# A change to a kernel

A Trainium2 kernel in Tile for eight cores. Each change is traced through the code before it is run; then its result is given, and at the end why.

## The inputs

From the reference program:

~~~python
kernel_name = 'mk_sandwich_d1_jaxref_r4_3a0c24'
~~~

The reference program's inputs, by name, type and shape, before any split over the cores:

~~~text
L0_attn_x: bfloat16 [16, 1024, 256]
L0_attn_Wq: bfloat16 [256, 256]
L0_attn_Wk: bfloat16 [256, 256]
L0_attn_Wv: bfloat16 [256, 256]
L0_attn_Wo: bfloat16 [256, 256]
L0_attn_lambda_q1: bfloat16 [8]
L0_attn_lambda_k1: bfloat16 [8]
L0_attn_lambda_q2: bfloat16 [8]
L0_attn_lambda_k2: bfloat16 [8]
L0_attn_subln_g: bfloat16 [16]
L0_ffn_gate_w: bfloat16 [32, 256]
L0_ffn_gate_b: bfloat16 [32]
L0_ffn_w1: bfloat16 [32, 257, 1024]
L0_ffn_w2: bfloat16 [32, 1025, 256]
~~~

## The kernel

This version passes the check below.

~~~python
import math
import ml_dtypes
import numpy as np
import concourse.bass as bass
import concourse.tile as tile
from concourse import mybir
from concourse.kernels.custom_comms.mesh import tile_mesh_einops_device
BF = mybir.dt.bfloat16
F32 = mybir.dt.float32
F16 = mybir.dt.float16
I16 = mybir.dt.int16
ACT = mybir.ActivationFunctionType
ALU = mybir.AluOpType
AX = mybir.AxisListType
GROUPS = [list(range(8))]
S = 1024
NT = 8
D = 256
LAMBDA_INIT = 0.8 - 0.6 * math.exp(-0.3 * 12)
EPS = 1e-5
SC = 128.0 * math.log2(math.e)
EXP_BIAS = float(round(127 * 128 - 128 * math.log2(1.5 * 1.0009)))
DVE_STEPS = (1, 6, 9, 14)
FREQ = np.array([1.0, 10.0, 100.0, float.fromhex("0x1.f40002p+9")], np.float32)
SAFE = 60.0
def input_shard_spec():
    ax = ("core_a", "core_b", "hbm")
    return {
        "L0_attn_x": (ax, None, None),
        "L0_ffn_w1": (ax, None, None),
        "L0_ffn_w2": (ax, None, None),
    }
def rope_tables():
    p = np.arange(128)
    col = np.arange(S)
    tok = (col % 128) * 8 + col // 128
    ang = (tok.astype(np.float32)[None, :] * FREQ[(p % 8) // 2][:, None]).astype(np.float32)
    ang = ang.astype(np.float64)
    return np.cos(ang).astype(np.float16), np.sin(ang).astype(np.float16)
def kernel(tc: tile.TileContext, ins: dict, outs: list) -> None:
    from contextlib import ExitStack
    with ExitStack() as ctx:
        _kernel(ctx, tc, ins, outs)
def _kernel(ctx, tc, ins, outs):
    nc = tc.nc
    V, A, G, PE = nc.vector, nc.scalar, nc.gpsimd, nc.tensor
    x_in = ins["L0_attn_x"]
    w1_in, w2_in = ins["L0_ffn_w1"], ins["L0_ffn_w2"]
    out = outs[0]
    const = ctx.enter_context(tc.sbuf_pool(name="const", bufs=1))
    pb = ctx.enter_context(tc.sbuf_pool(name="pb", bufs=2))
    pp = ctx.enter_context(tc.sbuf_pool(name="pp", bufs=11))
    wk = ctx.enter_context(tc.sbuf_pool(name="wk", bufs=2))
    ps_sc = ctx.enter_context(tc.psum_pool(name="ps_sc", bufs=3))
    ps_acc = ctx.enter_context(tc.psum_pool(name="ps_acc", bufs=1))
    ps_m = ctx.enter_context(tc.psum_pool(name="ps_m", bufs=1))
    def inline(arr, name):
        return nc.inline_tensor(np.ascontiguousarray(arr), name=name)
    xs = [pb.tile([128, NT, D], BF, name="xt") for _ in range(2)]
    xv = [x_in[b, :, :].rearrange("(p t) d -> p t d", p=128) for b in range(2)]
    for h in range(4):
        nc.sync.dma_start(out=xs[0][:, 2 * h : 2 * h + 2], in_=xv[0][:, 2 * h : 2 * h + 2])
    wq = {}
    ident = const.tile([128, 128], BF, name="ident")
    for nm in ("Wk", "Wq", "Wv", "Wo"):
        w = const.tile([128, 2, D], BF, name="w_" + nm)
        nc.scalar.dma_start(out=w[:], in_=ins["L0_attn_" + nm][:, :].rearrange("(k p) n -> p k n", p=128))
        wq[nm] = w
        if nm == "Wk":
            nc.scalar.dma_start(out=ident[:], in_=inline(np.eye(128).astype(ml_dtypes.bfloat16), "c_ident")[:, :])
    cos_np, sin_np = rope_tables()
    cosT = const.tile([128, S], F16, name="cosT")
    sinT = const.tile([128, S], F16, name="sinT")
    nc.sync.dma_start(out=cosT[:], in_=inline(cos_np, "c_cos")[:, :])
    nc.sync.dma_start(out=sinT[:], in_=inline(sin_np, "c_sin")[:, :])
    p_ = np.arange(128)
    misc_np = np.zeros((128, 8), np.float32)
    for j in range(4):
        misc_np[:, j] = np.where((p_ % 32) // 8 == j, SC / math.sqrt(8.0), 0.0)
    cmisc = const.tile([128, 8], F32, name="cmisc")
    nc.sync.dma_start(out=cmisc[:], in_=inline(misc_np, "c_misc")[:, :])
    oneh_np = np.zeros((4, 4, 32), np.float32)
    for a in range(4):
        oneh_np[a, a, :] = 1.0
    oneh = const.tile([4, 4, 32], BF, name="oneh")
    nc.sync.dma_start(out=oneh[:], in_=inline(oneh_np.astype(ml_dtypes.bfloat16), "c_oneh")[:, :, :])
    blk = const.tile([128, 16], BF, name="blk")
    blk_np = (p_[:, None] // 8 == np.arange(16)[None, :]).astype(ml_dtypes.bfloat16)
    nc.sync.dma_start(out=blk[:], in_=inline(blk_np, "c_blk")[:, :])
    mhalf = const.tile([128, 16], F32, name="mhalf")
    V.memset(mhalf[:], -0.5)
    lamv = const.tile([128, 4, 8], BF, name="lamv")
    for i, nm in enumerate(("lambda_q1", "lambda_k1", "lambda_q2", "lambda_k2")):
        nc.sync.dma_start(out=lamv[:, i, :], in_=ins["L0_attn_" + nm][:].partition_broadcast(128))
    gsub = const.tile([128, 1], BF, name="gsub")
    for r in range(8):
        nc.gpsimd.dma_start(out=gsub[16 * r : 16 * r + 16, :], in_=ins["L0_attn_subln_g"][:].unsqueeze(1))
    gw = const.tile([32, D], BF, name="gw")
    nc.sync.dma_start(out=gw[:], in_=ins["L0_ffn_gate_w"][:, :])
    gb = const.tile([32, 1], BF, name="gb")
    nc.sync.dma_start(out=gb[:], in_=ins["L0_ffn_gate_b"][:].unsqueeze(1))
    gbf = const.tile([32, 1], F32, name="gbf")
    V.tensor_copy(gbf[:], gb[:])
    w1s = const.tile([128, 4, 2, 1024], BF, name="w1s")
    w2s = const.tile([128, 4, 8, D], BF, name="w2s")
    b1s = const.tile([4, 1024], BF, name="b1s")
    b2s = const.tile([4, D], BF, name="b2s")
    def load_ffn(after):
        for a in range(4):
            V.tensor_copy(w1s[0:1, a, 0, 0:1], after)
            V.tensor_copy(w2s[0:1, a, 0, 0:1], after)
            nc.sync.dma_start(out=w1s[:, a], in_=w1_in[a, 0:256, :].rearrange("(k p) h -> p k h", p=128))
            nc.sync.dma_start(out=w2s[:, a], in_=w2_in[a, 0:1024, :].rearrange("(k p) h -> p k h", p=128))
        nc.sync.dma_start(out=b1s[:], in_=w1_in[:, 256, :])
        nc.sync.dma_start(out=b2s[:], in_=w2_in[:, 1024, :])
    wr = {}
    for nm in ("Wq", "Wk"):
        w = const.tile([128, 2, D], BF, name="wr_" + nm)
        V.tensor_scalar_mul(w[:, :, 0::2], wq[nm][:, :, 1::2], -1.0)
        V.tensor_copy(w[:, :, 1::2], wq[nm][:, :, 0::2])
        wr[nm] = w
    st_ = {"wide": True, "now": 0}
    def mt(shape, dtype, name):
        if st_["wide"]:
            return ps_sc.tile(shape, dtype, name=name, tag="sc")
        return ps_m.tile(shape, dtype, name=name, tag="m")
    late = {}
    def setup_late():
        gs = const.tile([128, 1], F32, name="gs")
        V.tensor_scalar_mul(gs[:], gsub[:], 1.0 - LAMBDA_INIT)
        wo = const.tile([128, 2, D], BF, name="wo")
        V.tensor_scalar_mul(wo[:], wq["Wo"][:], gs[:])
        lp = const.tile([128, 2, 8], F32, name="lp")
        V.tensor_tensor(lp[:], lamv[:, 0::2, :], lamv[:, 1::2, :], ALU.mult)
        ls = const.tile([128, 2], F32, name="ls")
        V.tensor_reduce(ls[:], lp[:], AX.X, ALU.add)
        le = const.tile([128, 2], F32, name="le")
        A.activation(le[:], ls[:], ACT.Exp)
        nlam = const.tile([128, 1], F32, name="nlam")
        V.tensor_tensor(nlam[:], le[:, 1:2], le[:, 0:1], ALU.subtract)
        V.tensor_scalar_add(nlam[:], nlam[:], -LAMBDA_INIT)
        gwT = const.tile([128, 2, 32], BF, name="gwT")
        gp = mt([128, 2, 32], BF, "gp")
        for k in range(2):
            PE.transpose(gp[:, k, :], gw[:, 128 * k : 128 * k + 128], ident[:32, :32])
        V.tensor_copy(gwT[:], gp[:])
        late.update(wo=wo, nlam=nlam, gwT=gwT)
    def rstd_of(mv, n):
        ve = wk.tile([128, NT], F32, name="ve", bufs=4)
        G.tensor_scalar(ve[:, :n], mv[:, :, 1], EPS, None, ALU.add)
        rs = wk.tile([128, NT], F32, name="rs", bufs=4)
        G.tensor_tensor(rs[:, :n], ve[:, :n], mhalf[:, :n], ALU.pow)
        return rs
    def ln_stats(src, n):
        mv = wk.tile([128, NT, 2], F32, name="mv", bufs=4)
        for t in range(n):
            st = wk.tile([128, 6], F32, name="st", bufs=4)
            V.bn_stats(st[:], src(t))
            V.bn_aggr(mv[:, t, :], st[:])
        return mv[:, :n, :], rstd_of(mv[:, :n, :], n)
    class Batch:
        pass
    HOLD, EVAC, WAIT = -1, -2, -3
    def par(*gens):
        live = [[g, 0] for g in gens]
        while live:
            if st_["wide"]:
                live.append(live.pop(0))
            it = next((it for it in live if it[1] <= st_["now"]), None)
            if it:
                try:
                    n = next(it[0]) or 1
                    while n < 0 and not st_["wide"]:
                        yield n
                        n = next(it[0]) or 1
                    it[1] = st_["now"] + max(n, 1) - 1
                except StopIteration:
                    live.remove(it)
                    continue
            yield
    def prep_ln(B, b):
        xt = xs[b]
        B.xn = pb.tile([128, NT, D], BF, name="xn", tag="xn", bufs=1)
        for h in range(4):
            mv, rs = ln_stats(lambda t: xt[:, 2 * h + t, :], 2)
            yield 2
            for t in range(2):
                eng = G if t and st_["wide"] else V
                eng.tensor_scalar(
                    B.xn[:, 2 * h + t, :], xt[:, 2 * h + t, :], mv[:, t, 0:1], rs[:, t : t + 1], ALU.subtract, ALU.mult
                )
            yield
    def load_x1():
        V.tensor_copy(xs[1][0:1, 0, 0:1], Bs[0].kT[0:1, 0, 0:1])
        nc.sync.dma_start(out=xs[1][:], in_=xv[1])
        yield 4
    def prep_xT(B):
        B.xT = pb.tile([128, 2, S], BF, name="xT", bufs=1)
        for t2 in range(4):
            tp = mt([128, 2, 2, 128], BF, "tp")
            for k in range(2):
                for t in range(2):
                    PE.transpose(tp[:, k, t, :], B.xn[:, 2 * t2 + t, 128 * k : 128 * k + 128], ident[:])
            yield EVAC
            V.tensor_copy(B.xT[:, :, 256 * t2 : 256 * t2 + 256], tp[:].rearrange("p k t c -> p k (t c)"))
            yield
    def prep_qk(B, c):
        if c == 0:
            B.kT = pb.tile([128, 2, S], BF, name="kT")
            B.qm = []
            B.big = pb.tile([128, 2, 2, 4], F32, name="big")
            G.memset(B.big[:], 0.0)
        wide = st_["wide"]
        qc = pb.tile([128, 4, S], BF, name="qm", bufs=4)
        B.qm.append(qc)
        n = 512 if wide else 256
        order = [(nm, h) for nm in ("Wk", "Wq") for h in range(S // n)]
        if wide:
            order = [("Wk", 0), ("Wq", 0), ("Wk", 1), ("Wq", 1)]
        add = V if wide else G
        for nm, h in order:
            sl = slice(n * h, n * h + n)
            ts = []
            pa = mt([128, 2, n], F32, "pa")
            for z, w in ((0, wq[nm]), (1, wr[nm])):
                for k in range(2):
                    PE.matmul(pa[:, z, :], w[:, k, 128 * c : 128 * c + 128], B.xT[:, k, sl], start=(k == 0), stop=(k == 1))
                if z == 0:
                    yield HOLD
            yield EVAC
            for z, tab in ((0, cosT), (1, sinT)):
                t1 = wk.tile([128, n], F32, name="t1", bufs=3)
                V.tensor_tensor(t1[:], pa[:, z, :], tab[:, sl], ALU.mult)
                ts.append(t1)
            if nm == "Wk":
                add.tensor_tensor(B.kT[:, c, sl], ts[0][:], ts[1][:], ALU.add)
            else:
                qT = wk.tile([128, n], BF, name="qT", bufs=2)
                yield
                V.tensor_tensor(qT[:], ts[0][:], ts[1][:], ALU.add)
                V.tensor_reduce(B.big[:, c, 1, h : h + 1], qT[:], AX.X, ALU.max, apply_absolute_value=True)
                for j in range(4):
                    V.tensor_scalar_mul(qc[:, j, sl], qT[:], cmisc[:, j : j + 1])
            yield
    def guard(B):
        for c in range(2):
            V.tensor_reduce(B.big[:, c, 0, 0:1], B.kT[:, c, :], AX.X, ALU.max, apply_absolute_value=True)
            yield
        red = wk.tile([128, 2, 2], F32, name="red", bufs=1)
        V.tensor_reduce(red[:], B.big[:], AX.X, ALU.max)
        pr = wk.tile([128, 2, 128], BF, name="pr", bufs=1)
        for c in range(2):
            V.tensor_tensor(
                pr[:, c, :],
                red[:, c, 0:1].broadcast_to([128, 128]),
                red[:, c, 1:2].broadcast_to([128, 128]),
                ALU.mult,
            )
        yield 2
        pg = mt([128, 2, 16], F32, "pg")
        for c in range(2):
            PE.matmul(pg[:, c, :], pr[:, c, :], blk[:], start=True, stop=True)
        yield EVAC
        mx = wk.tile([128, 1], F32, name="mx", bufs=1)
        V.tensor_reduce(mx[:], pg[:].rearrange("p c g -> p (c g)"), AX.X, ALU.max)
        V.tensor_scalar(mx[:], mx[:], SAFE * math.sqrt(8.0), None, ALU.is_le)
        B.unsafe = pb.tile([128, 1], mybir.dt.int32, name="unsafe")
        V.tensor_scalar(B.unsafe[:], mx[:], 0.5, None, ALU.is_lt)
        yield
    def fallback():
        for B, tag in zip(Bs, ("xn", "xT")):
            B.slow = pb.tile([128, NT, D], BF, name="slow" + tag, tag=tag, bufs=1)
            G.memset(B.slow[:], 0.0)
        either = wk.tile([1, 1], mybir.dt.int32, name="either", bufs=1)
        V.tensor_tensor(either[:], Bs[0].unsafe[0:1, :], Bs[1].unsafe[0:1, :], ALU.max)
        yield 4
        reg = nc.values_load(either[0:1, 0:1], min_val=0, max_val=1)
        yield 2
        with tc.If(reg > 0):
            for B in Bs:
                attention_with_max(B)
        yield
    def attention_with_max(B):
        with tc.For_i(0, 2, 1) as jj:
            with tc.For_i(0, NT, 1) as t:
                for c in range(2):
                    qd = wk.tile([128, 2, 128], BF, name="qd", bufs=1)
                    for jl in range(2):
                        V.tensor_copy(qd[:, jl : jl + 1, :], B.qm[c][:, bass.ds(2 * jj + jl, 1), bass.ds(128 * t, 128)])
                    for i in range(4):
                        vd = wk.tile([128, NT, 17], BF, name="vd", bufs=1)
                        V.tensor_copy(vd[:], B.va[:, :, bass.ds(17 * (8 * c + 2 * i) + 17 * jj, 17)])
                        oo = wk.tile([128, 2, 17], F32, name="oo", bufs=1)
                        for jl in range(2):
                            s = ps_sc.tile([128, 2, 512], F32, name="s", tag="sc")
                            for x in range(2):
                                PE.matmul(
                                    s[:, x, :],
                                    qd[32 * i : 32 * i + 32, jl, :],
                                    B.kT[32 * i : 32 * i + 32, c, 512 * x : 512 * x + 512],
                                    start=True,
                                    stop=True,
                                )
                            nm = wk.tile([128, 1], F32, name="nmx", bufs=1)
                            V.tensor_reduce(nm[:], s[:], AX.XY, ALU.max)
                            V.tensor_scalar_mul(nm[:], nm[:], -1.0 / SC)
                            Ps = wk.tile([128, 2, 512], I16, name="Ps", tag="ex_m", bufs=1)
                            A.activation(Ps[:].bitcast(BF), s[:], ACT.Exp, bias=nm[:], scale=1.0 / SC)
                            Pf = Ps[:].bitcast(BF).rearrange("p a b -> p (a b)")
                            tp = mt([128, NT, 128], BF, "tps")
                            for kt in range(NT):
                                PE.transpose(tp[:, kt, :], Pf[:, 128 * kt : 128 * kt + 128], ident[:])
                            PT = wk.tile([128, 2, 512], I16, name="PT", tag="ex_e", bufs=1)
                            Tf = PT[:].bitcast(BF).rearrange("p a b -> p (a b)")
                            V.tensor_copy(Tf, tp[:].rearrange("p k q -> p (k q)"))
                            po = ps_sc.tile([128, 17], F32, name="pos", tag="sc")
                            for kt in range(NT):
                                PE.matmul(po[:], Tf[:, 128 * kt : 128 * kt + 128], vd[:, kt, :], start=(kt == 0), stop=(kt == NT - 1))
                            V.tensor_copy(oo[:, jl, :], po[:])
                        rc = wk.tile([128, 2], F32, name="rcs", bufs=1)
                        V.reciprocal(rc[:].unsqueeze(2), oo[:, :, 16:17])
                        V.tensor_scalar_mul(rc[:, 1:2], rc[:, 1:2], late["nlam"][:])
                        for jl in range(2):
                            V.tensor_scalar_mul(oo[:, jl, 0:16], oo[:, jl, 0:16], rc[:, jl : jl + 1])
                        V.tensor_tensor(oo[:, 0, 0:16], oo[:, 0, 0:16], oo[:, 1, 0:16], ALU.add)
                        V.tensor_tensor(oo[:, 1, 0:16], oo[:, 0, 0:16], oo[:, 0, 0:16], ALU.mult)
                        ss = wk.tile([128, 1], F32, name="sss", bufs=1)
                        V.tensor_reduce(ss[:], oo[:, 1, 0:16], AX.X, ALU.add)
                        G.tensor_scalar(ss[:], ss[:], 1.0 / 16.0, EPS, ALU.mult, ALU.add)
                        G.tensor_tensor(ss[:], ss[:], mhalf[:, 0:1], ALU.pow)
                        V.tensor_scalar_mul(
                            B.slow[:, bass.ds(t, 1), bass.ds(16 * jj + 16 * (8 * c + 2 * i), 16)],
                            oo[:, 0:1, 0:16],
                            ss[:],
                        )
    def prep_v(B):
        B.va = pb.tile([128, NT, 288], BF, name="va")
        vh = B.va[:, :, 0:272].rearrange("p t (h e) -> p t h e", e=17)
        eng = V if st_["wide"] else G
        eng.memset(vh[:, :, :, 16:17], 1.0)
        eng.memset(B.va[:, :, 272:288], 0.0)
        for t in range(NT):
            pv = mt([128, D], F32, "pv")
            for k in range(2):
                PE.matmul(pv[:], B.xT[:, k, 128 * t : 128 * t + 128], wq["Wv"][:, k, :], start=(k == 0), stop=(k == 1))
            yield EVAC
            V.tensor_copy(vh[:, t, :, 0:16], pv[:].rearrange("p (h e) -> p h e", e=16))
            yield
    def normalise(B, hf, c, jj, oTs):
        T = mt([128, 2, 4, 128], BF, "T")
        for jl in range(2):
            for t in range(4):
                PE.transpose(T[:, jl, t, :], oTs[jl][:, 128 * t : 128 * t + 128], ident[:])
            if jl == 0:
                yield HOLD
        yield EVAC
        Tv = T[:].rearrange("p j t (i e) -> p (j t i) e", i=4)
        rc = wk.tile([128, 32], F32, name="rc")
        V.reciprocal(rc[:].unsqueeze(2), Tv[:, :, 16:17])
        V.tensor_scalar_mul(rc[:, 16:32], rc[:, 16:32], late["nlam"][:])
        o = wk.tile([128, 32, 16], F32, name="o", tag="o")
        V.tensor_tensor(o[:], Tv[:, :, 0:16], rc[:].unsqueeze(2).broadcast_to([128, 32, 16]), ALU.mult)
        a = wk.tile([128, 16, 16], F32, name="a")
        G.tensor_tensor(a[:], o[:, 0:16, :], o[:, 16:32, :], ALU.add)
        sq = o[:, 0:16, :]
        G.tensor_tensor(sq, a[:], a[:], ALU.mult)
        yield 3
        ss = wk.tile([128, 16], F32, name="ss")
        V.tensor_reduce(ss[:], sq, AX.X, ALU.add)
        G.tensor_scalar(ss[:], ss[:], 1.0 / 16.0, EPS, ALU.mult, ALU.add)
        rm = wk.tile([128, 16], F32, name="rm")
        G.tensor_tensor(rm[:], ss[:], mhalf[:], ALU.pow)
        G.tensor_tensor(
            B.anv[:, 4 * hf : 4 * hf + 4, c, :, jj, :],
            a[:].rearrange("p (t i) e -> p t i e", t=4),
            rm[:].rearrange("p (t i) -> p t i", t=4).unsqueeze(3).broadcast_to([128, 4, 4, 16]),
            ALU.mult,
        )
        yield
    def post_alloc(B):
        B.x1 = pb.tile([128, NT, D], F32, name="x1", bufs=1)
        B.xg = pb.tile([128, NT, D], BF, name="xg", bufs=1)
        B.lgs = pb.tile([32, S], F32, name="lgs", bufs=1)
        B.W = pb.tile([32, S], BF, name="W", bufs=1)
    def post(B, b, hf):
        while bk.urgent:
            yield WAIT
        I32 = mybir.dt.int32
        V.copy_predicated(
            B.an[:, 4 * hf : 4 * hf + 4, :].rearrange("p t d -> p (t d)").bitcast(I32),
            B.unsafe[:].broadcast_to([128, 2 * D]),
            B.slow[:, 4 * hf : 4 * hf + 4, :].rearrange("p t d -> p (t d)").bitcast(I32),
        )
        if hf == 0:
            post_alloc(B)
        yield from par(*[post_pair(B, b, 4 * hf + 2 * t2) for t2 in range(2)])
    def normal(dst, src, mv, rs):
        if not st_["wide"]:
            for t in range(2):
                V.tensor_scalar(dst[:, t, :], src[:, t, :], mv[:, t, 0:1], rs[:, t : t + 1], ALU.subtract, ALU.mult)
            return
        nmr = wk.tile([128, 2], F32, name="nmr", bufs=4)
        V.scalar_tensor_tensor(nmr[:], mv[:, :, 0], -1.0, rs[:, :2], ALU.mult, ALU.mult)
        for t in range(2):
            A.activation(dst[:, t, :], src[:, t, :], ACT.Identity, scale=rs[:, t : t + 1], bias=nmr[:, t : t + 1])
    def norm_add(po, dst, other, tmp=None):
        tmp = dst if tmp is None else tmp
        if st_["wide"]:
            mv, rs = ln_stats(lambda t: po[:, t, :], 2)
            yield
            normal(tmp, po, mv, rs)
            yield
            V.tensor_tensor(dst, tmp, other, ALU.add)
        else:
            V.tensor_copy(tmp, po[:])
            mv, rs = ln_stats(lambda t: tmp[:, t, :], 2)
            yield 3
            normal(tmp, tmp, mv, rs)
            G.tensor_tensor(dst, tmp, other, ALU.add)
    def post_pair(B, b, t0):
        tp = mt([128, 2, 2, 128], BF, "tpa")
        for k in range(2):
            for t in range(2):
                PE.transpose(tp[:, k, t, :], B.an[:, t0 + t, 128 * k : 128 * k + 128], ident[:])
        aT = wk.tile([128, 2, 2, 128], BF, name="aT")
        yield EVAC
        V.tensor_copy(aT[:], tp[:])
        yield
        po = mt([128, 2, D], F32, "po")
        for t in range(2):
            for k in range(2):
                PE.matmul(po[:, t, :], aT[:, k, t, :], late["wo"][:, k, :], start=(k == 0), stop=(k == 1))
            if t == 0:
                yield HOLD
        x1 = B.x1[:, t0 : t0 + 2, :]
        yield EVAC
        yield from norm_add(po, x1, xs[b][:, t0 : t0 + 2, :])
        yield 3
        mv, rs = ln_stats(lambda t: x1[:, t, :], 2)
        yield 3
        normal(B.xg[:, t0 : t0 + 2, :], x1, mv, rs)
        yield 2
        tg = mt([128, 2, 2, 128], BF, "tpg")
        for k in range(2):
            for t in range(2):
                PE.transpose(tg[:, k, t, :], B.xg[:, t0 + t, 128 * k : 128 * k + 128], ident[:])
        gT = wk.tile([128, 2, 256], BF, name="gT")
        yield EVAC
        V.tensor_copy(gT[:], tg[:].rearrange("p k t c -> p k (t c)"))
        yield
        pl = mt([32, 256], F32, "pl")
        for k in range(2):
            PE.matmul(pl[:], late["gwT"][:, k, :], gT[:, k, :], start=(k == 0), stop=(k == 1))
        yield EVAC
        V.tensor_scalar(B.lgs[:, 128 * t0 : 128 * t0 + 256], pl[:], gbf[:], None, ALU.add)
        yield
    def moe(B, b):
        bg = pb.tile([32, 2, S], F32, name="bg", tag="qm", bufs=4)
        rep, pe = bg[:, 0, :], bg[:, 1, :]
        lgs = B.lgs[:]
        m8 = wk.tile([32, 8], F32, name="m8")
        V.max(m8[:], lgs)
        V.match_replace(rep, m8[:], lgs, -3.0e38)
        nm = wk.tile([32, 1], F32, name="nm")
        V.tensor_scalar_mul(nm[:], m8[:, 0:1], -1.0)
        ssum = wk.tile([32, 1], F32, name="ssum")
        A.activation(pe, lgs, ACT.Exp, bias=nm[:], accum_out=ssum[:])
        yield 1
        V.tensor_tensor(rep, rep, lgs, ALU.not_equal)
        yield 3
        rsm = wk.tile([32, 1], F32, name="rsm")
        V.reciprocal(rsm[:], ssum[:])
        V.scalar_tensor_tensor(B.W[:], pe, rsm[:], rep, ALU.mult, ALU.mult)
        yield 2
        wt = wk.tile([128, NT, 32], BF, name="wt", bufs=1)
        wp = mt([128, NT, 32], BF, "wp")
        for t in range(NT):
            PE.transpose(wp[:, t, :], B.W[:, 128 * t : 128 * t + 128], ident[:32, :32])
        yield EVAC
        V.tensor_copy(wt[:], wp[:])
        yield
        pm = mt([32, D], F32, "pm")
        for t in range(NT):
            PE.matmul(pm[:], wt[:, t, :], B.xg[:, t, :], start=(t == 0), stop=(t == NT - 1))
            if t % 2 and t < 7:
                yield HOLD
        mg = wk.tile([32, D], BF, name="mg", bufs=1)
        yield EVAC
        V.tensor_copy(mg[:], pm[:])
        mr = wk.tile([32, D], BF, name="mr", bufs=1)
        tile_mesh_einops_device(tc, mr[:], mg[:], rearrange="R (S a) c -> S (R a) c", sizes={"a": 4}, replica_groups=GROUPS)
        yield 5
        mT = wk.tile([128, 2, 4, 32], BF, name="mT", bufs=1)
        G.memset(mT[:], 0.0)
        tp = mt([128, 2, 32], BF, "tpr")
        for k in range(2):
            PE.transpose(tp[:, k, :], mr[:, 128 * k : 128 * k + 128], ident[:32, :32])
        yield EVAC
        V.tensor_copy(mT[:, :, :, 0:8].rearrange("p k a r -> p k r a"), tp[:].rearrange("p k (r a) -> p k r a", a=4))
        yield 2
        hs = wk.tile([128, S], BF, name="hs", bufs=1)
        for q in range(4):
            sl = slice(256 * q, 256 * q + 256)
            ph = mt([128, 256], F32, "ph")
            for k in range(2):
                for a in range(4):
                    PE.matmul(ph[32 * a : 32 * a + 32, :], mT[:, k, a, :], w1s[:, a, k, sl], start=(k == 0), stop=False)
            for a in range(4):
                PE.matmul(ph[32 * a : 32 * a + 32, :], oneh[:, a, :], b1s[:, sl], start=False, stop=True)
            yield EVAC
            V.tensor_copy(hs[:, sl], ph[:])
            yield
        yield 1
        A.activation(hs[:], hs[:], ACT.Gelu)
        yield 3
        hT = wk.tile([128, 8, 128], BF, name="hT", bufs=1)
        for q in range(2):
            th = mt([128, 4, 128], BF, "th")
            for k in range(4):
                PE.transpose(th[:, k, :], hs[:, 128 * (4 * q + k) : 128 * (4 * q + k) + 128], ident[:])
            yield EVAC
            V.tensor_copy(hT[:, 4 * q : 4 * q + 4, :], th[:])
            yield
        yield 1
        po2 = mt([128, D], F32, "po2")
        for k in range(8):
            for a in range(4):
                PE.matmul(po2[32 * a : 32 * a + 32, :], hT[:, k, 32 * a : 32 * a + 32], w2s[:, a, k, :], start=(k == 0), stop=False)
            if k % 2:
                yield HOLD
        for a in range(4):
            PE.matmul(po2[32 * a : 32 * a + 32, :], oneh[:, a, :], b2s[:], start=False, stop=True)
        os_ = wk.tile([128, D], BF, name="os_", bufs=1)
        yield EVAC
        V.tensor_copy(os_[:], po2[:])
        oall = wk.tile([32, D], BF, name="oall", bufs=1)
        with tc.collective(replica_groups=GROUPS, shared_outs=[oall[:]], sems=1) as cc:
            (recv,) = cc.sems
            inc = 0
            for a in range(4):
                inc += cc.remote_dma_broadcast_einops(
                    oall[a::4, :], os_[32 * a : 32 * a + 8, :], remote_sem=recv, rearrange="R S c -> S R c"
                )
            cc.wait_inc(recv, inc, acquire=[oall[:]])
        yield 5
        y = pb.tile([128, NT, D], BF, name="y", tag="xn", bufs=1)
        yield from par(*[final(B, b, y, oall, w) for w in range(2)])
    def final(B, b, y, oall, w):
        for t2 in (w, w + 2):
            po = mt([128, 2, D], F32, "po")
            for t in range(2):
                tt = 2 * t2 + t
                PE.matmul(po[:, t, :], B.W[:, 128 * tt : 128 * tt + 128], oall[:], start=True, stop=True)
            yo = wk.tile([128, 2, D], F32, name="yo")
            yield EVAC
            yield from norm_add(po, y[:, 2 * t2 : 2 * t2 + 2, :], B.x1[:, 2 * t2 : 2 * t2 + 2, :], yo[:])
            emit(b, y, t2)
            yield
    ov = out[:, :, :].rearrange("(r b) (p t) d -> b p r t d", b=2, p=128)
    def emit(b, y, h2):
        tl = slice(2 * h2, 2 * h2 + 2)
        ev = pb.tile([128, 8, 2, D], BF, name="ev", tag="qm", bufs=4)
        tile_mesh_einops_device(
            tc,
            ev[:].rearrange("p r t d -> p r (t d)"),
            y[:, tl].rearrange("p t d -> p (t d)"),
            repeat="R p c -> S p R c",
            replica_groups=GROUPS,
        )
        for r in range(8):
            q = nc.scalar if st_["wide"] and r % 2 else nc.sync
            q.dma_start(out=ov[b, :, r, tl], in_=ev[:, r])
    class Background:
        def __init__(self):
            self.q = []
            self.urgent = []
            self.side = []
            self.ready = {"q": 0, "urgent": 0, "side": 0}
            self.held = None
            self.evac = False
        def start(self):
            if self.held and self.evac:
                self.step()
        def add(self, gen, front=False):
            (self.urgent if front else self.q).append(gen)
        def step(self, names=("urgent", "q", "side")):
            for name in (self.held,) if self.held else names:
                gens = getattr(self, name)
                if self.ready[name] > st_["now"] and not self.held:
                    continue
                while gens:
                    try:
                        n = next(gens[0]) or 1
                    except StopIteration:
                        print("BGDONE", gens[0].gi_code.co_name if hasattr(gens[0],"gi_code") else "", name, len(bk_log))
                        gens.pop(0)
                        self.held = None
                        continue
                    if n == WAIT:
                        break
                    self.held = name if n < 0 else None
                    self.evac = n == EVAC
                    self.ready[name] = st_["now"] + n - 1
                    return
        def drain(self, gen):
            while gen in self.q:
                self.ready = dict.fromkeys(self.ready, 0)
                self.step(("q", "side"))
    bk_log = []
    bk = Background()
    def attention_step_qk(B, n, hf, c, j, kt):
        out_ = []
        scs = [ps_sc.tile([128, 2, 512], F32, name="sc", tag="sc") for _ in range(2)]
        for i in range(4):
            PE.matmul(
                scs[i // 2][:, i % 2, :],
                B.kT[32 * i : 32 * i + 32, c, 128 * kt : 128 * kt + 128],
                B.qm[c][32 * i : 32 * i + 32, j, 512 * hf : 512 * hf + 512],
                start=True,
                stop=True,
            )
        todo = None
        for u, sc in enumerate(scs):
            P = pp.tile([128, 2, 512], BF, name="P")
            if u and n % 16 in DVE_STEPS:
                t = wk.tile([128, 2, 512], I16, name="ex_t", bufs=1)
                V.tensor_scalar(t[:], sc[:], EXP_BIAS, 0.0, ALU.add, ALU.max)
                todo = (P, t)
            else:
                A.activation(P[:], sc[:], ACT.Exp, scale=1.0 / SC)
            out_.append(P)
        return out_, todo
    def exp_dve(P, t):
        m = wk.tile([128, 2, 512], I16, name="ex_m", bufs=1)
        e = wk.tile([128, 2, 512], I16, name="ex_e", bufs=1)
        V.tensor_scalar(m[:], t[:], 0x007F, 0x3F00, ALU.bitwise_and, ALU.bitwise_or)
        V.tensor_scalar(e[:], t[:], 0x7F80, None, ALU.bitwise_and)
        V.tensor_tensor(m[:].bitcast(BF), t[:].bitcast(BF), m[:].bitcast(BF), ALU.mult)
        V.tensor_tensor(P[:], e[:].bitcast(BF), m[:].bitcast(BF), ALU.add)
    def attention_step_pv(B, acc, c, j, kt, Ps):
        for i in range(4):
            H = c * 8 + 2 * i + j // 2
            PE.matmul(
                acc[32 * i : 32 * i + 32, :], B.va[:, kt, 17 * H : 17 * H + 32], Ps[i // 2][:, i % 2, :], start=(kt == 0), stop=(kt == NT - 1)
            )
    def run(gen):
        for _ in gen:
            pass
    Bs = [Batch(), Batch()]
    run(prep_ln(Bs[0], 0))
    run(prep_xT(Bs[0]))
    run(prep_qk(Bs[0], 0))
    run(prep_v(Bs[0]))
    setup_late()
    st_["wide"] = False
    need = {}
    def later(key, *gens):
        need[key] = gens[-1]
        for g in gens:
            bk.add(g)
    def when(ready, gen):
        while not ready():
            yield WAIT
        yield from gen
    def mark(gen, B, name):
        yield from gen
        B.done.add(name)
    for B in Bs:
        B.done = set()
    later((0, 1), mark(prep_qk(Bs[0], 1), Bs[0], "qk"))
    later((1, 0), when(lambda: "ln" in Bs[1].done, prep_xT(Bs[1])), prep_qk(Bs[1], 0), prep_v(Bs[1]))
    later((1, 1), mark(prep_qk(Bs[1], 1), Bs[1], "qk"), when(lambda: all("guard" in B.done for B in Bs), fallback()))
    bk.side += [load_x1(), mark(prep_ln(Bs[1], 1), Bs[1], "ln")]
    bk.side += [when(lambda B=B: "qk" in B.done, mark(guard(B), B, "guard")) for B in Bs]
    steps = [
        (b, hf, c, j, kt)
        for b in range(2)
        for hf in range(2)
        for c in range(2)
        for j in range(4)
        for kt in range(NT)
    ]
    LAG = 4
    with tc.manual_schedule(engines={mybir.EngineType.PE, mybir.EngineType.DVE}):
        pend = []
        oTs = []
        acc = ended = todo = None
        seen = set()
        for n in range(len(steps) + LAG):
            st_["now"] = n
            if ended:
                ended()
                ended = None
            bk_log.append(n)
            bk.start()
            if todo:
                exp_dve(*todo)
                todo = None
            if n < len(steps):
                b, hf, c, j, kt = steps[n]
                if (b, c) in need and (b, c) not in seen:
                    seen.add((b, c))
                    bk.drain(need[(b, c)])
                Ps, todo = attention_step_qk(Bs[b], n, hf, c, j, kt)
                pend.append((steps[n], Ps))
            if n == 8:
                load_ffn(pend[0][1][0][0:1, 0, 0:1])
            if n >= LAG:
                (b, hf, c, j, kt), Ps = pend.pop(0)
                B = Bs[b]
                if kt == 0:
                    acc = ps_acc.tile([128, 512], F32, name="acc")
                    if j == 0 and c == 0 and hf == 0:
                        B.an = pb.tile([128, NT, D], BF, name="an")
                        B.anv = B.an[:].rearrange("p t (c i jj e) -> p t c i jj e", c=2, i=4, jj=2)
                attention_step_pv(B, acc, c, j, kt, Ps)
                if kt == NT - 1:
                    def ended(acc=acc, B=B, b=b, hf=hf, c=c, j=j):
                        oT = wk.tile([128, 512], BF, name="oT", bufs=4)
                        V.tensor_copy(oT[:], acc[:])
                        oTs.append(oT)
                        if j % 2:
                            bk.add(normalise(B, hf, c, j // 2, oTs[-2:]), front=True)
                            if j == 3 and c == 1:
                                bk.add(post(B, b, hf))
                                if hf == 1:
                                    bk.add(moe(B, b))
            if not ended:
                bk.step()
        ended()
    st_["wide"] = True
    bk.held = None
    while bk.urgent:
        st_["now"] += 100
        bk.step(("urgent",))
    bk.q = [par(*bk.q[:-1])] + bk.q[-1:]
    while bk.urgent or bk.held or bk.q or bk.side:
        st_["now"] += 100
        bk.step()
~~~

## The check

Each version is built for the chip and then run in the instruction-level simulator with its race detector on. The run must end, and the outputs must be finite and agree with the reference within bounds. A version can fail by a data race, a semaphore race, a deadlock, NaN or inf, wrong values, a read of memory that it has not written, or a refusal by the build. The simulator fills memory that was never written with NaN and refuses most reads of bytes that still belong to an earlier tile. Tile gives a tile its slot at its first write; tiles of one tag take their slots in the order in which the code first writes them, while other ready work may be reordered; a deadlock over slots is found when the kernel is built.

## Change 1, to the kernel above

~~~diff
--- before.py
+++ after.py
@@ -5,6 +5,8 @@
 import concourse.tile as tile
 from concourse import mybir
 from concourse.kernels.custom_comms.mesh import tile_mesh_einops_device
+from concourse.libnrt import PhysicalAddress
+from concourse.replica_groups import get_dma_mask_from_physical, logical_to_physical_core_id
 BF = mybir.dt.bfloat16
 F32 = mybir.dt.float32
 F16 = mybir.dt.float16
@@ -544,8 +546,13 @@
             cc.wait_inc(recv, inc, acquire=[oall[:]])
         yield 5
         y = pb.tile([128, NT, D], BF, name="y", tag="xn", bufs=1)
-        yield from par(*[final(B, b, y, oall, w) for w in range(2)])
-    def final(B, b, y, oall, w):
+        if not st_["wide"]:
+            yield from par(*[final(B, b, y, oall, w) for w in range(2)])
+            return
+        evs = [pb.tile([128, 8, 2, D], BF, name="ev", tag="qm", bufs=4) for _ in range(4)]
+        with tc.collective(replica_groups=GROUPS, shared_outs=[ev[:] for ev in evs], sems=4) as cc:
+            run(par(*[final(B, b, y, oall, w, (cc, evs)) for w in range(2)]))
+    def final(B, b, y, oall, w, direct=None):
         for t2 in (w, w + 2):
             po = mt([128, 2, D], F32, "po")
             for t in range(2):
@@ -554,9 +561,37 @@
             yo = wk.tile([128, 2, D], F32, name="yo")
             yield EVAC
             yield from norm_add(po, y[:, 2 * t2 : 2 * t2 + 2, :], B.x1[:, 2 * t2 : 2 * t2 + 2, :], yo[:])
-            emit(b, y, t2)
+            if direct:
+                emit_direct(b, y, t2, *direct)
+            else:
+                emit(b, y, t2)
             yield
     ov = out[:, :, :].rearrange("(r b) (p t) d -> b p r t d", b=2, p=128)
+    def emit_direct(b, y, h2, cc, evs):
+        ev = evs[h2]
+        piece = y[:, 2 * h2 : 2 * h2 + 2]
+        for arm in tc.SwitchCoreId([mybir.EngineType.Pool, mybir.EngineType.SP], n=128):
+            rank = arm.logical % 8
+            if rank:
+                root = PhysicalAddress.from_phys(logical_to_physical_core_id(arm.logical - rank))
+                cc.remote_dma(
+                    ev[:, rank].rearrange("p t d -> p (t d)"),
+                    piece.rearrange("p t d -> p (t d)"),
+                    remote_sem=cc.sems[h2],
+                    pid=root.pnc,
+                    routing_id=root.rid,
+                    dma_engine_mask=get_dma_mask_from_physical(arm.pa.phys, root.phys),
+                )
+            else:
+                cc.wait_entry_barrier(synchronizes=[ev[:]])
+                inc = 0
+                for r in range(1, 8):
+                    src = logical_to_physical_core_id(arm.logical + r)
+                    inc += get_dma_mask_from_physical(src, arm.pa.phys).bit_count()
+                cc.wait_inc(cc.sems[h2], inc, acquire=[ev[:]])
+                tl = slice(2 * h2, 2 * h2 + 2)
+                for r in range(8):
+                    nc.sync.dma_start(out=ov[b, :, r, tl], in_=ev[:, r] if r else piece)
     def emit(b, y, h2):
         tl = slice(2 * h2, 2 * h2 + 2)
         ev = pb.tile([128, 8, 2, D], BF, name="ev", tag="qm", bufs=4)
~~~

### Trace

1. The hunks, in order.
- Hunk 1 imports `PhysicalAddress`, `get_dma_mask_from_physical` and `logical_to_physical_core_id`.
- Hunk 2, in `moe`: when wide, four `ev` tiles (tag `qm`, bufs 4) and one collective with four semaphores. Both `final` generators run inside it through `run(par(...))`.
- Hunk 2 also gives `final` a `direct` argument.
- Hunk 3: `final` calls `emit_direct` when `direct` is set. The new `emit_direct` sends the piece to rank 0 of the eight, and only rank 0 waits and writes `ov` for that piece.

2. Which batch takes the new path? `if not st_["wide"]` is read when the generator reaches `y`. After the attention loop the code sets `st_["wide"] = True`, and `bk.q = [par(*bk.q[:-1])] + bk.q[-1:]` leaves `moe(Bs[1], 1)` last, so batch 1 goes through the new path. If batch 0's `moe` has not yet reached `y` at that point, it goes through it too, before batch 1. All cores run the same Python, so they agree.

3. Can `run(par(...))` spin for ever, since `st_["now"]` does not advance inside it? `par` picks an entry with `it[1] <= st_["now"]` and sets `it[1] = now + max(n, 1) - 1`. Wide `final` yields `EVAC` (-2, giving now + 0), the two bare yields of `norm_add` (1, giving now + 0) and its own bare yield. The `yield 3` lies in the non-wide branch. Every entry stays ready, each generator makes two trips (`t2` = w, w + 2) and stops. The loop ends.

4. Does that order still fit PSUM? The two generators alternate. Each holds one `po` of [128, 2, 256] F32, 2 KiB, from tag `sc` with three slots. Each `po` is read by statistics and `normal` before its generator asks for the next. Two are live at most, so three slots suffice.

5. Slots of `qm`. A `qc` is 4 x 1024 x 2 = 8192 bytes, `bg` is 2 x 1024 x 4 = 8192, and `ev` is 8 x 2 x 256 x 2 = 8192. The slot size does not grow. Four live `ev` tiles need all four slots.
- Batch 1's `bg` is read last by `V.scalar_tensor_tensor(B.W[:], pe, rsm[:], rep, ...)`, and `wp`, `mr` and `oall` all come later.
- The `qm` tiles of both batches are read last by attention and `fallback`, both earlier in the code.
- An earlier `ev` is released by its output DMAs.
- No older reader depends on one of the four new tiles, so no cycle over slots appears. If batch 0 came this way too, its four tiles end with their own output DMAs or sends before the next allocation.

6. Names and shapes. `direct` is `(cc, evs)`, so `emit_direct(b, y, t2, *direct)` matches `(b, y, h2, cc, evs)`. For `h2` = 0, 1, 2, 3 the piece `y[:, 2*h2 : 2*h2+2]` is [128, 2, 256], flattened to [128, 512] BF16. `ev[:, rank]` is also [128, 2, 256], flattened alike. Both sides are SBUF at 1024 contiguous bytes per partition and no cast, so the DMA form is legal. `return` inside `moe` leaves it a generator.

7. Is the piece written before it is sent? `V.tensor_tensor(dst, tmp, other, ALU.add)` in wide `norm_add` writes exactly `y[:, 2*t2 : 2*t2+2, :]`, and `emit_direct` follows it in the same generator. The read goes through the tile `y`, so Tile orders the send or the root's local output DMA behind that write. `y` has tag `xn`, and no later `xn` tile exists after batch 1.

8. Which ranks write which bytes of `ev`? Rank 1 writes `ev[:, 1]` on the root, rank 4 writes `ev[:, 4]`, and rank 7 writes `ev[:, 7]`. Nobody writes `ev[:, 0]`. Does the root read it? `in_=ev[:, r] if r else piece` takes `piece` for r = 0, so no unwritten byte is read. On ranks 1 to 7 no local `ev` is read.

9. Semaphore count. Piece `h2` uses `cc.sems[h2]` alone, four for `sems=4`. The sender's mask is `get_dma_mask_from_physical(arm.pa.phys, root.phys)`. The receiver sums `bit_count()` of the mask over r = 1..7, with source and destination in the same order. The Trainium skill's DMA page says that each participating engine posts a +1 and only the full count means landed. A mask's bit count agrees with one increment per selected engine. Seven senders share one semaphore, but one wait takes the whole sum, so early increments of one sender cannot stand in for another's. How `remote_dma` counts internally is not printed.

10. Entry order: may a sender write the root's `ev` before the root's old tile is free? All four are `shared_outs`, and every send goes through `cc`. The root, which sends nothing, calls `cc.wait_entry_barrier(synchronizes=[ev[:]])` itself. The builder's handling of four such calls is not shown.

11. Deadlock between cores? Root waits on `sems[0]` for pieces numbered 0 from ranks 1 to 7. Those pieces depend on the senders' own `oall`, `W` and `x1`, none of which waits for the root's later work. Even if the root's Pool stalls there, delaying its `rstd_of` for the next piece, the senders proceed. Pool and SP are the only engines in the switch, and the V and A work of `final` lies outside it. No cycle.

12. Core arithmetic. Logical 5 has rank 5 and root `logical - 5` = 0; logical 13 has rank 5 and root 8. The receiver's `arm.logical + r` runs 1..7 above its root. Senders and receivers agree.

13. Output coverage. Before the change each core wrote all eight `r` of each piece into its own `ov`. Now only the `rank == 0` arm has the output DMA. For batch 1, `ov[1, :, r, tl]` on ranks 1 to 7 is written by no printed line. If the check reads every core's output, that half is unwritten and NaN. If it reads one gathered copy from rank 0, it is complete: r = 0..7 for h2 = 0..3 covers all tokens. The output specification and the comparison's choice of core are not printed. `input_shard_spec` names inputs only.

14. Race on the root's output. Pieces are disjoint in `tl`, batches in `b` and ranks in `r`, so no two DMAs write one element.

15. Weighing. Slots, counts, shapes, ordering and termination close. The open matter is step 13: seven cores leave batch 1 unwritten, which shows as NaN only if their copies are compared. The riskiest new access is the root's read of `ev[:, r]`, closed by `cc.wait_inc(cc.sems[h2], inc, acquire=[ev[:]])`. The construction consistently collects a complete result on rank 0, so a pass is somewhat the likelier outcome, with NaN on the other cores the main alternative.

Verdict before the run: it passes the check (chance of passing: 56 in 100).

### Result

The version passed the check.

## Why change 1 passed

A near version read memory that it had not written, or went out of bounds:

~~~text
concourse.bass_interp.WorkerFailure: Worker process crashed during simulation: 2 (exit code 1), 3 (exit code 1), 4 (exit code 1), 5 (exit code 1), 6 (exit code 1), 7 (exit code 1), 8 (exit code 1)
Worker 2 raised RuntimeError: Attempt to read data for sbuf tensor ev_7493 (id: 1322) accessed memory that's potentially conflicting with
- ev_6777 (line 598, id: 1194)
~~~

From that version to this one:

~~~diff
--- before.py
+++ after.py
@@ -571,5 +571,5 @@
         ev = evs[h2]
         piece = y[:, 2 * h2 : 2 * h2 + 2]
-        for arm in tc.SwitchCoreId([mybir.EngineType.Pool], n=128):
+        for arm in tc.SwitchCoreId([mybir.EngineType.Pool, mybir.EngineType.SP], n=128):
             rank = arm.logical % 8
             if rank:
@@ -590,8 +590,7 @@
                     inc += get_dma_mask_from_physical(src, arm.pa.phys).bit_count()
                 cc.wait_inc(cc.sems[h2], inc, acquire=[ev[:]])
-        tl = slice(2 * h2, 2 * h2 + 2)
-        for r in range(8):
-            q = nc.scalar if r % 2 else nc.sync
-            q.dma_start(out=ov[b, :, r, tl], in_=ev[:, r] if r else piece)
+                tl = slice(2 * h2, 2 * h2 + 2)
+                for r in range(8):
+                    nc.sync.dma_start(out=ov[b, :, r, tl], in_=ev[:, r] if r else piece)
     def emit(b, y, h2):
         tl = slice(2 * h2, 2 * h2 + 2)
~~~

The riskiest place is ranks 1 to 7. They allocate four `ev` tiles but never receive into them: every send goes to `root`. Their `ev` slots therefore stay unwritten. The code keeps this sound by placing the output loop in the `else` arm, where `rank` is 0. There `ev[:, 1]` to `ev[:, 7]` are filled by seven senders, and r = 0 takes `piece` instead. `cc.wait_inc(cc.sems[h2], inc, acquire=[ev[:]])` holds no engine; it makes the later reads of `ev` on that core wait for the count.

The near version had the loop after the switch, so all eight cores ran `in_=ev[:, r] if r else piece`. Its message lists workers 2 to 8, seven of them, and omits worker 1, likely the root. Worker 2 read `ev_7493`, whose bytes still belonged to `ev_6777`. Counting on from the near diff's header, line 598 is `ev = pb.tile(...)` in `emit`: an earlier tile of tag `qm`.

The deciding rule, that the simulator refuses most reads of bytes that still belong to an earlier tile, comes from the check and the message. Moving the loop into the arm, with SP added to the switch for `nc.sync`, removes those reads.

On a chip. No chip run of this version is shown, and a pass in the simulator leaves that open.

The trace in hindsight. Step 8 decided it: "On ranks 1 to 7 no local `ev` is read"; the near version shows what happens otherwise. 

Step 13's doubt is settled for this check: batch 1 left unwritten on seven cores' outputs is not faulted. How the outputs are compared stays unprinted, so the verdict leaned on a guess there. Step 10 rested on the builder's unseen handling of the entry barrier. Step 2's open case closes: the `emit` tile in the near message means batch 0 likely finished on the old path.

To carry over. When a broadcast becomes a gather to one core, check that every read of the receive buffer sits in the arm of the core that receives, and that the root's own slice is read from its source. Also ask which cores' outputs are compared.
